# Three-layer TAG graph convolution with residual and layer norm

A Trainium2 kernel in raw Bass, and a series of changes to it. Each change is traced through the code, then its result is given.

The kernel first counts edge heads with compare rows and PE matmuls, gathers edge windows by indirect DMA from the Pool queue, and turns them into one-hot batches on the Vector engine. The PE multiplies those batches in `build` into two alternating `BB` banks, and the Scalar engine's `columns` copies each group into the dense adjacency `A8`. Three layers follow, each with products for k = 3 down to 0 in which each hop, k < 3, multiplies `A8` and `AT` by the `V` of k + 1; Scalar and Vector evict each k > 0 product into `V` as a high and a low part, and the last layer adds the residual and normalises. Counting semaphores order the five engines, `trailing` sets the order of group and eviction work on Scalar and Vector, and `within` places some PE items inside a later hop. A final flag sends inputs that break the fast path's assumptions to a general path.

## The inputs

The reference program's inputs, by name, type and shape:

~~~text
x: float32 [3125, 256]
src: int32 [50000]
dst: int32 [50000]
edge_type_8: int32 [50000]
L0_gnn_W1: float32 [4, 256, 256]
L0_gnn_b1: float32 [256]
L0_gnn_W2: float32 [4, 256, 256]
L0_gnn_b2: float32 [256]
L0_gnn_W3: float32 [4, 256, 256]
L0_gnn_b3: float32 [256]
~~~

## The kernel

This version passes the check below. Parts that the changes do not touch are left out, as marked.

~~~python
from contextlib import ExitStack
import concourse.bass as bass
from concourse import mybir
P = 128
N = 3125
E = 50000
F = 256
NT = 25
NP = NT * P
TAIL = N - (NT - 1) * P
GD = 4
GS = 5
GW = GS * GD
NW = -(-N // GD)
NG = -(-NW // GS)
NQ = 3
QW = 7
JW = QW * P
HP = 125
HN = N // HP
CHUNK = ((0, 2), (2, 4), (4, 7))
KEYS = NT * GD
WIN = 128
GRAN = 16
BV = 8
NB = -(-NW // BV)
NO = 3
CST = 14
WQ, WT, WP = 3, 12, 17
AHEAD = 4
AQ = (0, 1, 2, 3)
AL = (3, 8, 12, 16, 20, 23)
FAR = 10000.0
RB = 4
SC = 2048.0
SV = 16.0
EPS = 1e-5
HALF = 64
XL = 2 * NT + 16
NCH = -(-E // P)
PT = 9
LOW = 2.0 ** -10
HIGH = 60000.0
AMAX = 87.5
NAM = 4 * NT
ALU = mybir.AluOpType
ACT = mybir.ActivationFunctionType
AX = mybir.AxisListType
# ... lines 49 to 54 left out
def rows(t):
    return P if t < NT - 1 else TAIL
# ... lines 57 to 76 left out
def general_path(nc, x, edges, Ws, bb, vd, out, A8, bank, cst, dg, w, g, lnb, identf, onesf, S, s_msg):
# ... lines 78 to 80 left out
    def take(n, dt=F32):
        v = region[:, at[0]:at[0] + 4 * n].bitcast(dt)
        at[0] += 4 * n
        return v
# ... lines 85 to 97 left out
    def op(name, fn, inc=1):
        line.append((name, fn, inc))
    def loop(fns, lp):
        line.append(("loop", fns, lp))
    def opened(e):
        e.sem_inc(S["s_ld"], 1)
        e.sem_inc(S["s_turn"], 1)
# ... lines 105 to 115 left out
    DG = bank[7]
    op("pe", lambda e: e.matmul(DG[:, 0:NT], oh[:, 0:P], oh[:, 0:NT], start=True, stop=False, skip_group_check=True))
    loops = [0]
    def deg_dve(e, i, n0):
        e.wait_ge(S["s_ld"], i + n0 + 1)
        e.tensor_scalar(oh[:, 0:P], iot[:, 0:P], dlo[:, bass.ds(i, 1)], None, ALU.is_equal)
        e.tensor_scalar(oh[:, P:P + NT], iot[:, 0:NT], dhi[:, bass.ds(i, 1)], None,
                        ALU.is_equal).then_inc(S["s_lp"], 1)
    def deg_pe(e, i, n0):
        e.wait_ge(S["s_lp"], i + n0 + 1)
        e.matmul(DG[:, 0:NT], oh[:, 0:P], oh[:, P:P + NT], start=False, stop=False,
                 skip_group_check=True).then_inc(S["s_ld"], 1)
# ... lines 128 to 141 left out
    def turned(t):
        for c in range(2):
            op("pe", lambda e, c=c: e.transpose(bank[6][:, c * P:(c + 1) * P], gt[:, c * P:(c + 1) * P],
                                                identf[:, :]))
        op("dve", lambda e: e.tensor_copy(gTs[:, :, t * P:(t + 1) * P],
                                          bank[6][:, 0:F].rearrange("p (c m) -> p c m", c=2)))
    def project(L, k, t, acc, first):
        for c in range(2):
            op("pe", lambda e, c=c: e.matmul(acc, gTs[:, c, t * P:(t + 1) * P], Wf[:, c, k, :],
                                             start=(first and c == 0), stop=False, skip_group_check=True))
    def v_out(t, acc, b):
        op("dve", lambda e: e.tensor_scalar(wt, acc, cst[:, 0, t:t + 1], None, ALU.mult))
        op("sp", lambda e: e.dma_start(vd[b][t * P:(t + 1) * P, :], wt), 16)
# ... lines 155 to 159 left out
    for L in range(3):
# ... lines 161 to 167 left out
        for k in (2, 1, 0):
            for q in range(NQ):
# ... lines 170 to 174 left out
                loops[0] += 1
                def hop_dve(e, i, n0, q=q):
                    e.wait_ge(S["s_ld"], i + n0 + 1)
                    e.tensor_copy(smi[:, 0:1], srcI[:, bass.ds(i, 1)])
                    e.tensor_scalar(sm[:, 0:1], dstF[:, bass.ds(i, 1)], float(-q * PT * P), None,
                                    ALU.add).then_inc(S["s_lp"], 1)
                    e.wait_ge(S["s_lp"], 2 * i + n0 + n0 - NCH + 1)
                    e.tensor_scalar(oh, iot, sm[:, 0:1], None, ALU.is_equal).then_inc(S["s_lp"], 1)
                def hop_pool(e, i, n0, ms=s_msg[loops[0] - 1], src=vd[(k + 1) % 2 if k < 2 else 1]):
                    e.wait_ge(S["s_lp"], 2 * i + n0 + n0 - NCH + 1)
                    e.sem_inc(S["s_pl"], 1)
                    e.indirect_dma_start(msg, None, src[:, :],
                                         bass.IndirectOffsetOnAxis(ap=smi[:, 0:1], axis=0)).then_inc(ms, 16)
                def hop_pe(e, i, n0, ms=s_msg[loops[0] - 1], tiles=tiles, accs=accs):
                    e.wait_ge(S["s_lp"], 2 * i + n0 + n0 - NCH + 2)
                    e.wait_ge(ms, i * 16 + 16)
                    for n, t in enumerate(tiles):
                        mm = e.matmul(accs[t], oh[:, n * P:(n + 1) * P], msg, start=False, stop=False,
                                      skip_group_check=True)
                    mm.then_inc(S["s_ld"], 1)
# ... lines 195 to 246 left out
    return run
def groups_of(t):
    last = [-1] + [min(NG - 1, (P * (i + 1) - 1) // GW) for i in range(NT)]
    return list(range(last[t] + 1, last[t + 1] + 1)) if t < NT else []
def trailing(sched, empty, split):
    out = []
    held = None
    for it in sched:
        if it[0] == "T":
            out.append(it)
            continue
        L, k, t = it[1:]
        if k == 2 and held:
            out.append(held)
            held = None
        if (L, k) == (0, 2):
            gs = [("B", gi) for gi in groups_of(t + 1)]
            before = ("P", 0, 2, t - 1), ("V", 0, 2, t - 1)
            out += (gs[:empty] + ([before[0]] if t else []) + gs[empty:split] + ([before[1]] if t else [])
                    + gs[split:])
            if t == NT - 1:
                out += [it, ("V",) + it[1:]]
            continue
        out.append(it)
        if held:
            out.append(held)
        held = ("V",) + it[1:] if k > 0 else None
        if held and (L, k) != (0, 3):
            out.append(held)
            held = None
    return out
def bass_tag_gnn_layernorm(nc, x, table, heads, edges, Ws, bs, vd, degd, out):
    SCHED = schedule()
# ... lines 280 to 289 left out
    with ExitStack() as ctx:
        def sb(name, shape, dt):
            return ctx.enter_context(nc.sbuf_tensor(name, shape, dt))
        def ps(name, shape, dt):
            return ctx.enter_context(nc.psum_tensor(name, shape, dt))
        def sem(name):
            return ctx.enter_context(nc.semaphore(name))
        A8 = sb("A8", [P, NT, NP], F8)
        V = [sb(f"V{i}", [P, NT, 512], F16) for i in range(2)]
        AT = sb("AT", [P, NP], F16)
# ... lines 300 to 328 left out
        OB = w12[:, 0:NO * P * BV].rearrange("p (r j v) -> p r j v", r=NO, v=BV)
        OK = w12[:, 3072:3072 + NO * KEYS * BV].rearrange("p (r j v) -> p r j v", r=NO, v=BV)
# ... lines 331 to 335 left out
        LT = ([v0[:, i * JW:(i + 1) * JW] for i in range(14)] + [g1[:, i * JW:(i + 1) * JW] for i in range(10)]
              + [AT[:, 0:JW]])
        iotaJ = AT[:, JW:2 * JW]
        G = g1[:, 8960:8960 + 4 * JW].bitcast(I32).rearrange("p (q s e) -> p q s e", q=QW, s=2)
# ... lines 340 to 356 left out
        PB = [bank[bank_of[e]] for e in range(len(p_of))]
        TB = bank[3:5]
        BB = bank[5:7]
        names = ("s_h s_w s_b s_cst s_cnt s_idx s_gat s_wk s_ki s_kt s_kb s_ka s_lt s_la s_hs s_vis s_ev s_ob s_dw s_dr s_dz s_dt s_wq s_wi s_deg s_dg s_sq s_cs "
                 "s_whi s_wp s_x s_ps s_a1 s_d1 s_a2 s_v s_gx s_g s_tp s_th s_tl s_z s_ln s_sd s_o s_dd s_st s_ck s_pk s_flag s_turn s_lp s_ld s_pl s_at s_sg s_dl").split()
        S = {n: sem(n) for n in names}
# ... lines 363 to 369 left out
        def ending(eng, name):
            eng.wait_ge(S["s_flag"], 1)
            bad = eng.value_load(flag[0:1, 0:1], min_val=0, max_val=1)
            with eng.If(bad != 0):
                general(eng, name)
        @block.sync
        def _(sp):
            def store(t):
                sp.wait_ge(S["s_o"], t + 1)
                sp.dma_start(out[t * P:t * P + rows(t), :], g[0:rows(t), t % RB, :]).then_inc(s_ol[t % RB], 16)
            sp.dma_start(hI, heads.rearrange("(p i) -> p i", i=HN)).then_inc(S["s_h"], 16)
            for c in range(2):
                sp.dma_start(Wraw[:, 4 * c:4 * c + 4, :], Ws[0][:, c * P:(c + 1) * P, :].rearrange("k f n -> f k n"))\
                  .then_inc(S["s_w"], 16)
            for i in range(RB):
                sp.dma_start(xr[:, i, :], x[i * P:(i + 1) * P, :]).then_inc(s_xl[i], 16)
            for L in range(3):
                sp.dma_start(bb[:, L, :], bs[L].rearrange("(a n) -> a n", a=1).broadcast_to([P, F])).then_inc(S["s_b"], 16)
            sp.wait_ge(S["s_dw"], 2)
            sp.dma_start(degd.rearrange("(q p w) -> p q w", q=QW, w=GD), dgw[:, :, :]).then_inc(S["s_dr"], 16)
            sp.wait_ge(S["s_dr"], 16)
            sp.dma_start(dgT[:, :], degd[0:NP].rearrange("(a b) -> a b", b=P)).then_inc(S["s_dt"], 16)
            for i in range(RB, XL):
                if i < NT + RB:
                    sp.wait_ge(S["s_gx"], i - RB + 1)
                elif i < NT + 16 + RB:
                    sp.wait_ge(S["s_wq"], 3 * (i - RB - NT) + 3)
                else:
                    sp.wait_ge(S["s_z"], i - RB - NT - 16 + 1)
                if NT <= i < NT + 16:
                    L, c, k = 1 + (i - NT) // 8, (i - NT) // 4 % 2, (i - NT) % 4
                    sp.dma_start(xr[:, i % RB, :], Ws[L][k, c * P:(c + 1) * P, :]).then_inc(s_xl[i % RB], 16)
                    continue
                t = i if i < NT else i - NT - 16
                sp.dma_start(xr[0:rows(t), i % RB, :], x[t * P:t * P + rows(t), :]).then_inc(s_xl[i % RB], 16)
                if i - NT - 16 - RB >= 0:
                    store(i - NT - 16 - RB)
            for t in range(NT - RB, NT):
                store(t)
            for i in range(RB):
                sp.wait_ge(s_ol[i], 16 * len(range(i, NT, RB)))
            ending(sp, "sp")
        @block.gpsimd
        def _(pool):
            iota = dict(channel_multiplier=0, allow_small_or_imprecise_dtypes=True)
            pool.memset(ones16[:, 0:1], 1.0).then_inc(S["s_cst"], 1)
            pool.iota(iotaJ, pattern=[[1, JW]], base=0, **iota).then_inc(S["s_cst"], 1)
            pool.memset(ones16[:, 1:2], 0.5).then_inc(S["s_cst"], 1)
            pool.iota(thr[:, 0, :], pattern=[[GD * P, QW]], base=0, channel_multiplier=GD,
                      allow_small_or_imprecise_dtypes=True).then_inc(S["s_cst"], 1)
            pool.wait_ge(S["s_cst"], 4)
            pool.tensor_scalar(thr[:, 1, :], thr[:, 0, :], 1.5, 0.0, ALU.add, ALU.add).then_inc(S["s_cst"], 1)
            pool.iota(thS[:, :], pattern=[[-2, GD + 1]], base=GD, **iota).then_inc(S["s_cst"], 1)
            pool.memset(identf[:, :], 0.0).then_inc(S["s_cst"], 1)
            pool.wait_ge(S["s_cst"], 7)
            pool.affine_select(out=identf[:, :], in_=identf[:, :], compare_op=ALU.not_equal, fill=1.0, base=0,
                               pattern=[[-1, P]], channel_multiplier=1).then_inc(S["s_cst"], 1)
            pool.iota(iotaB, pattern=[[1, P], [0, BV]], base=0, **iota).then_inc(S["s_cst"], 1)
            pool.memset(want[:, 0:1], float(E)).then_inc(S["s_cst"], 1)
            pool.memset(want[:, 1:2], 0.0).then_inc(S["s_cst"], 1)
            pool.memset(want[:, 2:3], 15.0).then_inc(S["s_cst"], 1)
            pool.memset(onesf[:, :], 1.0).then_inc(S["s_cst"], 1)
            pool.memset(A8[:, :, (NG - 1) * GW:NP], 0.0).then_inc(S["s_cst"], 1)
            pool.wait_ge(S["s_idx"], 1)
            for c, (q0, q1) in enumerate(CHUNK):
                for q in range(q0, q1):
                    pool.indirect_dma_start(G[:, q, :, :].rearrange("p s e -> p (s e)"), None, table[:, :],
                                            bass.IndirectOffsetOnAxis(ap=idx[:, q:q + 1], axis=0)).then_inc(s_gl[c], 16)
            pool.wait_ge(S["s_w"], 32)
            hl = Whl[:, 0].rearrange("p c k n -> p (c k) n")
            pool.tensor_scalar(Wsc, Wraw, SV * SC, None, ALU.mult).then_inc(S["s_wp"], 1)
            pool.wait_ge(S["s_whi"], 1)
            pool.wait_ge(S["s_wp"], 1)
            pool.tensor_scalar(Wraw, hl[:, :, 0:F], SC, None, ALU.mult).then_inc(S["s_wp"], 1)
            pool.wait_ge(S["s_wp"], 2)
            pool.tensor_tensor(hl[:, :, F:512], Wsc, Wraw, ALU.subtract).then_inc(S["s_wp"], 1)
            pool.wait_ge(S["s_cs"], 1)
            for t in range(NT):
                pool.wait_ge(s_xl[t % RB], 16 * (t // RB + 1))
                if t >= RB:
                    pool.wait_ge(S["s_tp"], t - RB + 1)
                pool.tensor_scalar(g[:, t % RB, :], xr[:, t % RB, :], cst[:, 2, t:t + 1], 0.0, ALU.mult,
                                   ALU.add).then_inc(S["s_gx"], 1)
            for t in range(NT):
                pool.wait_ge(S["s_ev"], groups_of(t)[-1] + 1)
                src = A8[0:HALF, NT - 1, t * P:(t + 1) * P]
                pool.tensor_copy(AT[0:HALF, t * P:(t + 1) * P], src).then_inc(S["s_at"], 1)
                pool.wait_ge(S["s_at"], 2 * t + 1)
                pool.tensor_scalar(AT[HALF:P, t * P:(t + 1) * P], AT[0:HALF, t * P:(t + 1) * P], 1.0 / SC, 0.0, ALU.mult,
                                   ALU.add).then_inc(S["s_at"], 1)
            for i in range(16):
                L, c, k = 1 + i // 8, i // 4 % 2, i % 4
                raw = xr[:, (NT + i) % RB, :]
                pool.wait_ge(S["s_wi"], i + 1)
                pool.tensor_scalar(raw, raw, SV, 0.0, ALU.mult, ALU.add).then_inc(S["s_wq"], 1)
                pool.wait_ge(S["s_wq"], 3 * i + 1)
                pool.tensor_tensor(raw, raw, Whl[:, L, c, k, 0:F], ALU.subtract).then_inc(S["s_wq"], 1)
                pool.wait_ge(S["s_wq"], 3 * i + 2)
                pool.tensor_scalar(Whl[:, L, c, k, F:512], raw, SC, 0.0, ALU.mult, ALU.add).then_inc(S["s_wq"], 1)
            ending(pool, "pool")
        @block.scalar
        def _(act):
            act.wait_ge(S["s_cst"], 1)
            act.activation(lnb[:, 0, 0:1], ones16[:, 0:1], ACT.Sign)
            act.wait_ge(S["s_cst"], 2)
            act.wait_ge(S["s_hs"], 2)
            for i in AL:
                act.activation(LT[i][0:HP, :], iotaJ[0:HP, :], ACT.Sign, bias=hb[:, i:i + 1]).then_inc(S["s_la"], 1)
            act.wait_ge(S["s_w"], 32)
            act.activation(Whl[:, 0].rearrange("p c k n -> p (c k) n")[:, :, 0:F], Wraw, ACT.Copy,
                           scale=SV).then_inc(S["s_whi"], 1)
            act.wait_ge(S["s_cst"], CST)
            for c, (q0, q1) in enumerate(CHUNK):
                n0, n1 = q0 * P, min(q1 * P, NB * BV)
                act.wait_ge(S["s_dl"], c + 1)
                for q in [q for q in AQ if q0 <= q < q1]:
                    for i in range(GD + 1):
                        n = (q * (GD + 1) + i) * P
                        act.activation(v0[:, n:n + P], gf[:, q * P:(q + 1) * P], ACT.Sign, scale=2.0,
                                       bias=thS[:, i:i + 1], accum_out=cS[:, q, i:i + 1]).then_inc(S["s_sg"], 1)
                act.wait_ge(S["s_kt"], c + 1)
                act.activation(KBb[:, n0:n1], TB[1][:, 0:n1 - n0], ACT.Copy).then_inc(S["s_ka"], 1)
            act.activation(thS[:, 0:2], onesf[:, :], ACT.Sqrt)
            def columns(gi):
                n = min(GS, NW - gi * GS)
                act.wait_ge(S["s_vis"], gi + 1)
                act.activation(A8[:, :, gi * GW:gi * GW + n * GD].rearrange("p a (g w) -> p a g w", w=GD),
                               BB[gi % 2][:, 0:n * KEYS].rearrange("p (g a w) -> p a g w", a=NT, w=GD),
                               ACT.Copy, saturate=False).then_inc(S["s_ev"], 1)
            for gi in groups_of(0):
                columns(gi)
            act.wait_ge(S["s_dg"], 2)
            act.activation(dg[:, 2, :], dg[:, 1, :], ACT.Sqrt).then_inc(S["s_sq"], 1)
            act.wait_ge(S["s_cs"], 1)
            for it in trailing(SCHED, 1, 3):
                if it[0] == "B":
                    columns(it[1])
                    continue
                if it[0] == "T":
                    _, L, t = it
                    j = t_no[(L, t)]
                    act.wait_ge(S["s_tp"], j + 1)
                    act.activation(gT[:, t, :, 0, :], TB[j % 2][:, 0:F].rearrange("p (c m) -> p c m", c=2),
                                   ACT.Copy, scale=1.0 / SC).then_inc(S["s_th"], 1)
                    continue
                what, L, k, t = it
                e = pe_no[(L, k, t)]
                if what == "V":
# ... lines 518 to 520 left out
                    act.activation(V[vbuf[(L, k)]][0:r, t, 0:F], PB[e][0:r, 0:F], ACT.Copy,
                                   scale=1.0 / SC).then_inc(S["s_a2"], 1)
                    if (L, k) == (0, 1) and t < 16:
                        i = NT + t
                        act.wait_ge(s_xl[i % RB], 16 * (i // RB + 1))
                        act.wait_ge(S["s_vis"], NG)
                        act.activation(Whl[:, 1 + t // 8, t // 4 % 2, t % 4, 0:F], xr[:, i % RB, :], ACT.Copy,
                                       scale=SV).then_inc(S["s_wi"], 1)
                    continue
                act.wait_ge(S["s_ps"], e + 1)
# ... lines 531 to 533 left out
                if k > 0:
                    sc = cst[:, 0, t:t + 1]
                elif L < 2:
                    sc = 1.0 / SV
                else:
                    sc = cst[:, 4, t:t + 1]
                act.activation(t1[:, e % RB, :], lo, ACT.Copy, scale=sc).then_inc(S["s_a1"], 1)
                if k == 0 and L == 2:
                    act.wait_ge(S["s_ln"], t + 1)
                    act.activation(lnb[:, t % RB, 8:9], lnb[:, t % RB, 7:8], ACT.Sqrt).then_inc(S["s_sd"], 1)
            ending(act, "act")
        @block.tensor
        def _(pe):
            pe.wait_ge(S["s_cst"], 3)
            def emptied(was):
                if was[1] > 0:
                    pe.wait_ge(S["s_v"], v_no[was] + 1)
                else:
                    pe.wait_ge(S["s_d1"], pe_no[was] + 1)
            def build(gi):
                if gi == len(groups_of(0)):
                    emptied(p_of[last_init])
                if gi >= 2:
                    pe.wait_ge(S["s_ev"], gi - 1)
                for k in range(min(GS, NW - gi * GS)):
                    vis = GS * gi + k
                    b = vis // BV
                    if k == 0 or vis % BV == 0:
                        pe.wait_ge(S["s_ob"], 2 * b + 2)
                    mm = pe.matmul(BB[gi % 2][:, k * KEYS:(k + 1) * KEYS], OB[:, b % NO, :, vis % BV],
                                   OK[:, b % NO, :, vis % BV], start=(k == 0), stop=True, skip_group_check=True)
                mm.then_inc(S["s_vis"], 1)
            for i in range(HN):
                on_act = sum(a <= i for a in AL)
                if i in AL:
                    pe.wait_ge(S["s_la"], on_act)
                else:
                    pe.wait_ge(S["s_lt"], i + 1 - on_act)
# ... lines 572 to 574 left out
            mm.then_inc(S["s_cnt"], 1)
            pe.wait_ge(S["s_cst"], CST)
            for c, (q0, q1) in enumerate(CHUNK):
                pe.wait_ge(S["s_ki"], c + 1)
                pe.wait_ge(S["s_kb"], c)
                pe.wait_ge(S["s_ka"], c)
                for m in range(2):
                    for q in range(q1 - q0):
                        src = tf[:, 384 * m + q * P:384 * m + (q + 1) * P]
                        mm = pe.transpose(TB[m][:, q * P:(q + 1) * P], src, identf[:, :])
                mm.then_inc(S["s_kt"], 1)
            for gi in groups_of(0):
                build(gi)
            pe.wait_ge(S["s_dt"], 16)
            pe.transpose(bank[7][:, 0:NT], dgT[:, :], identf[0:NT, 0:NT]).then_inc(S["s_deg"], 1)
            pe.wait_ge(S["s_wp"], 3)
            def work(it, within={}):
                if it[0] == "T":
                    _, L, t = it
# ... lines 594 to 609 left out
                elif bank_of[e] > 4:
                    pe.wait_ge(S["s_ev"], len(groups_of(0)))
                if (L, k, t) == (0, 1, 0):
                    pe.wait_ge(S["s_ev"], NG)
# ... lines 614 to 623 left out
                if k < 3:
                    src = V[vbuf[(L, k + 1)]]
                    coming = groups_of(t + 1) if (L, k) == (0, 2) else []
                    if (L, k) == (0, 2):
                        pe.wait_ge(S["s_ev"], groups_of(t)[-1] + 1)
                    for a in range(NT):
                        for other in within.get(a, ()):
# ... lines 631 to 638 left out
                        if a < NT - 1:
                            mm = pe.matmul(acc[:, :], A8[:, a, t * P:(t + 1) * P], src[:, a, :], start=False,
                                           stop=False, skip_group_check=True)
                            continue
                        if (L, k) == (0, 2):
                            pe.wait_ge(S["s_at"], 2 * t + 2)
                        mm = pe.matmul(acc[:, 0:F], AT[:, t * P:(t + 1) * P], src[:, a, 0:F], start=False,
                                       stop=True, skip_group_check=True)
                mm.then_inc(S["s_ps"], 1)
                if (L, k, t) == (2, 0, 13):
                    pe.wait_ge(S["s_ck"], 1)
                    pe.transpose(bank[7][0:15, 0:P], chk[:, 0:15], identf[:, :]).then_inc(S["s_pk"], 1)
                if (L, k, t) == (2, 0, 18):
                    pe.wait_ge(S["s_ck"], 2)
                    pe.matmul(bank[7][0:1, 128:130], onesf[:, 0:1], chk[:, 15:17], start=True, stop=True)
                    pe.matmul(bank[7][0:1, 130:131], onesf[0:15, 0:1], chk[0:15, 21:22], start=True,
                              stop=True).then_inc(S["s_pk"], 1)
            within = {}
            for it in SCHED:
                k, t = (3, it[2]) if it[0] == "T" else it[2:]
                if k == 3 and it[1] == 0 and t >= AHEAD + 2 * (it[0] == "T"):
                    within.setdefault(t - AHEAD - 2 * (it[0] == "T"), []).append(it)
                elif it[1] > 0 and (t == NT - 1 and k == 3 or k == 3 and t == NT - 2 and it[0] == "P"):
                    within.setdefault(WT if it[0] == "T" else WP if t == NT - 1 else WQ, []).append(it)
                elif (k, t) == (2, 0):
                    work(it, within)
                    within = {}
                else:
                    work(it)
            ending(pe, "pe")
        @block.vector
        def _(dve):
            dve.wait_ge(S["s_h"], 16)
            dve.tensor_scalar(hs, hI, 1.0 / GD, None, ALU.mult).then_inc(S["s_hs"], 1)
            dve.wait_ge(S["s_hs"], 1)
            dve.wait_ge(S["s_cst"], 2)
            dve.tensor_scalar(hb, hs, -1.0, -0.125, ALU.mult, ALU.add).then_inc(S["s_hs"], 1)
            for i in range(HN):
                if i in AL:
                    continue
                dve.tensor_scalar(LT[i][0:HP, :], iotaJ[0:HP, :], hs[:, i:i + 1], None, ALU.is_gt).then_inc(S["s_lt"], 1)
            dve.wait_ge(S["s_cnt"], 1)
            dve.tensor_scalar(idx[:, 0:QW], bank[7][:, 0:QW], 0.5 * HP * len(AL) - 1.0, 0.0, ALU.add, ALU.max).then_inc(S["s_idx"], 1)
            kk = 0
            def link(ins):
                nonlocal kk
                kk += 1
                ins.then_inc(S["s_wk"], 1)
                dve.wait_ge(S["s_wk"], kk)
            dve.wait_ge(S["s_cst"], CST)
            junk = 0
            for c, (q0, q1) in enumerate(CHUNK):
                dve.wait_ge(s_gl[c], 16 * (q1 - q0))
                n = q1 - q0
                def part(ap, at):
                    return ap[:, at:at + n * P].rearrange("p (q e) -> p q e", q=n)
                s_, d_ = G[:, q0:q1, 0, :], G[:, q0:q1, 1, :]
                ai, bi = part(wf.bitcast(I32), 0), part(wf.bitcast(I32), 384)
                kf, sq, dl = part(wf, 0), part(wf, 384), part(gf, q0 * P)
                link(dve.tensor_tensor(dl, d_, thr[:, 1, q0:q1].unsqueeze(2).broadcast_to([P, n, P]), ALU.subtract))
                dve.sem_inc(S["s_dl"], 1)
                for q in [q for q in range(q0, q1) if q not in AQ]:
                    for i in range(GD):
                        last = dve.tensor_scalar(v0[:, 3072 + junk * P:3072 + (junk + 1) * P], gf[:, q * P:(q + 1) * P],
                                                 i - 1.5, None, ALU.is_equal, ALU.add, accum_out=dgw[:, q, i:i + 1])
                        junk += 1
                if c == 2:
                    last.then_inc(S["s_dw"], 1)
                    dve.wait_ge(S["s_sg"], len(AQ) * (GD + 1))
                    link(dve.tensor_tensor(cD[:, :, :], cS[:, :, 0:GD], cS[:, :, 1:GD + 1], ALU.subtract))
                    dve.tensor_scalar(dgw[:, 0:len(AQ), :], cD[:, :, :], 0.5, None, ALU.mult).then_inc(S["s_dw"], 1)
                link(dve.tensor_scalar(bi, s_, P - 1, None, ALU.bitwise_and))
                link(dve.tensor_scalar(ai, s_, 7, None, ALU.logical_shift_right))
                if c:
                    dve.wait_ge(S["s_kt"], c)
                link(dve.tensor_copy(part(tf, 384), bi))
                link(dve.tensor_tensor(sq, dl, dl, ALU.mult))
                link(dve.scalar_tensor_tensor(kf, ai, float(GD), dl, ALU.mult, ALU.add))
                link(dve.tensor_scalar(sq, sq, 2.5, FAR, ALU.is_gt, ALU.mult))
                dve.tensor_tensor(part(tf, 0), kf, sq, ALU.add).then_inc(S["s_ki"], 1)
                n0, n1 = q0 * P, min(q1 * P, NB * BV)
                dve.wait_ge(S["s_kt"], c + 1)
                dve.tensor_scalar(KKb[:, n0:n1], TB[0][:, 0:n1 - n0], 1.5, None, ALU.add).then_inc(S["s_kb"], 1)
            nb = 0
            def onehots(gi):
                nonlocal nb
                while nb < NB and BV * nb <= GS * (gi + 1) - 1:
                    if nb == 0:
                        dve.wait_ge(S["s_kb"], len(CHUNK))
                        dve.wait_ge(S["s_ka"], len(CHUNK))
                    if nb >= NO:
                        dve.wait_ge(S["s_vis"], (BV * (nb - NO) + BV - 1) // GS + 1)
                    at = slice(BV * nb, BV * (nb + 1))
                    dve.tensor_tensor(OB[:, nb % NO, :, :], iotaB, KBb[:, at].unsqueeze(1).broadcast_to([P, P, BV]),
                                      ALU.is_equal).then_inc(S["s_ob"], 1)
                    dve.tensor_tensor(OK[:, nb % NO, :, :], iotaB[:, 0:KEYS, :],
                                      KKb[:, at].unsqueeze(1).broadcast_to([P, KEYS, BV]),
                                      ALU.is_equal).then_inc(S["s_ob"], 1)
                    nb += 1
            for gi in groups_of(0):
                onehots(gi)
            nd = 0
            def dl_(ins):
                nonlocal nd
                nd += 1
                ins.then_inc(S["s_dd"], 1)
                dve.wait_ge(S["s_dd"], nd)
            dve.wait_ge(S["s_deg"], 1)
            dve.tensor_copy(dg[:, 0, :], bank[7][:, 0:NT]).then_inc(S["s_dg"], 1)
            dve.wait_ge(S["s_dg"], 1)
            dve.tensor_scalar(dg[:, 1, :], dg[:, 0, :], 1.0, None, ALU.max).then_inc(S["s_dg"], 1)
            dve.wait_ge(S["s_dg"], 2)
            dl_(dve.reciprocal(dg[:, 3, :], dg[:, 1, :]))
            dl_(dve.tensor_scalar(dg[:, 4, :], dg[:, 0, :], 1.0, None, ALU.min))
            dl_(dve.tensor_tensor(cst[:, 0, :], dg[:, 3, :], dg[:, 4, :], ALU.mult))
            dl_(dve.tensor_scalar(cst[:, 1, :], cst[:, 0, :], SC, None, ALU.mult))
            dve.wait_ge(S["s_sq"], 1)
            dl_(dve.reciprocal(dg[:, 5, :], dg[:, 2, :]))
            dl_(dve.tensor_tensor(dg[:, 6, :], dg[:, 5, :], dg[:, 1, :], ALU.mult))
            dl_(dve.tensor_tensor(dg[:, 7, :], dg[:, 6, :], dg[:, 2, :], ALU.add))
            dl_(dve.tensor_scalar(cst[:, 2, :], dg[:, 7, :], 0.5 * SC, None, ALU.mult))
            dl_(dve.reciprocal(dg[:, 5, :], dg[:, 7, :]))
            dl_(dve.tensor_scalar(cst[:, 3, :], dg[:, 5, :], 2.0 / SV, None, ALU.mult))
            dve.tensor_scalar(cst[:, 4, :], dg[:, 5, :], 2.0 / (SV * SC), None, ALU.mult).then_inc(S["s_cs"], 1)
            onehots(len(groups_of(0)) + 2)
            dve.wait_ge(S["s_cs"], 1)
            dve.wait_ge(S["s_b"], 48)
            nst = nam = 0
            def largest(col, ap, axis):
                nonlocal nst
                dve.tensor_reduce(stat[:, col:col + 1], ap, axis, ALU.max,
                                  apply_absolute_value=True).then_inc(S["s_st"], 1)
                nst += 1
            def verdict(part):
                if part == 0:
                    verdict_maxima()
                elif part == 1:
                    verdict_ranges()
                else:
                    dve.wait_ge(S["s_pk"], 2)
                    dl_(dve.tensor_copy(chk[0:1, 24:27], bank[7][0:1, 128:131]))
                    dl_(dve.tensor_tensor(chk[0:1, 28:31], chk[0:1, 24:27], want[:, 0:3], ALU.not_equal))
                    dve.tensor_reduce(flag[:, 0:1], chk[0:1, 28:31], AX.X, ALU.max).then_inc(S["s_flag"], 1)
            def verdict_maxima():
                assert nam == NAM
                dve.wait_ge(S["s_st"], nst)
                dl_(dve.tensor_reduce(chk[:, 0:12], stat[:, 0:12 * NT].rearrange("p (m t) -> p m t", t=NT), AX.X,
                                      ALU.max))
                dl_(dve.tensor_copy(chk[:, 12:15], stat[:, 12 * NT:12 * NT + 3]))
                dl_(dve.tensor_reduce(chk[:, 15:16], dg[:, 0, :], AX.X, ALU.add))
                dl_(dve.tensor_reduce(chk[:, 17:18], ast[:, :], AX.X, ALU.max))
                dve.tensor_scalar(chk[:, 16:17], chk[:, 17:18], AMAX, None, ALU.is_ge).then_inc(S["s_ck"], 1)
            def verdict_ranges():
                dve.wait_ge(S["s_pk"], 1)
                dl_(dve.tensor_reduce(chk[0:15, 18:19], bank[7][0:15, 0:P], AX.X, ALU.max))
                dl_(dve.tensor_scalar(chk[0:15, 19:20], chk[0:15, 18:19], LOW, None, ALU.is_ge))
                dl_(dve.tensor_scalar(chk[0:15, 20:21], chk[0:15, 18:19], HIGH, None, ALU.is_le))
                dve.tensor_tensor(chk[0:15, 21:22], chk[0:15, 19:20], chk[0:15, 20:21],
                                  ALU.mult).then_inc(S["s_ck"], 1)
            for it in trailing(SCHED, 3, 5):
                if it[0] == "B":
                    onehots(it[1])
                    continue
                if it[0] == "T":
                    _, L, t = it
                    j = t_no[(L, t)]
                    dve.wait_ge(S["s_th"], j + 1)
                    dve.scalar_tensor_tensor(gT[:, t, :, 1, :], gT[:, t, :, 0, :], -SC,
                                             TB[j % 2][:, 0:F].rearrange("p (c m) -> p c m", c=2),
                                             ALU.mult, ALU.add).then_inc(S["s_tl"], 1)
                    if L:
                        largest(9 * NT + j, gT[:, t, :, 0, :], AX.XY)
                    continue
                what, L, k, t = it
                e = pe_no[(L, k, t)]
# ... lines 814 to 818 left out
                if what == "V":
# ... lines 820 to 824 left out
                    dve.scalar_tensor_tensor(lo, vb[0:r, t, 0:F], -SC, hi[0:r, :], ALU.mult,
                                             ALU.add).then_inc(S["s_v"], 1)
                    if (L, k) not in ((0, 3), (0, 2)):
                        if t == NT - 1:
# ... lines 829 to 835 left out
                    if k < 3 and L > 0 and nam < NAM:
                        a_, i_ = nam // 4, nam % 4
                        dve.tensor_reduce(ast[:, nam:nam + 1], A8[:, a_, 800 * i_:800 * i_ + 800].bitcast(U8), AX.X,
                                          ALU.max).then_inc(S["s_st"], 1)
                        nam += 1
                        nst += 1
                    continue
                if k > 0:
# ... lines 844 to 846 left out
                    dve.scalar_tensor_tensor(hi, hi, cst[:, 1, t:t + 1], t1[:, e % RB, :], ALU.mult,
                                             ALU.add).then_inc(S["s_d1"], 1)
                elif L < 2:
                    j = t_no[(L + 1, t)]
# ... lines 851 to 853 left out
                    dve.scalar_tensor_tensor(we, hi, SC / SV, t2[:, t % 2, :], ALU.mult,
                                             ALU.add).then_inc(S["s_d1"], 1)
                    dve.wait_ge(S["s_d1"], e + 1)
                    dve.wait_ge(S["s_tp"], j - RB + 1)
                    dve.tensor_scalar(g[:, j % RB, :], we, 0.0, None, ALU.max).then_inc(S["s_g"], 1)
                else:
                    i = NT + 16 + t
# ... lines 861 to 863 left out
                    r = rows(t)
                    dve.tensor_tensor(t2[:, t % 2, :], xr[:, i % RB, :], bb[:, 2, :], ALU.add).then_inc(S["s_z"], 1)
                    dve.wait_ge(S["s_a1"], e + 1)
                    dve.scalar_tensor_tensor(we, hi, cst[:, 3, t:t + 1], t1[:, e % RB, :], ALU.mult,
                                             ALU.add).then_inc(S["s_d1"], 1)
                    dve.wait_ge(S["s_d1"], e + 1)
                    dve.wait_ge(S["s_z"], t + 1)
# ... lines 871 to 873 left out
                    dl_(dve.bn_aggr(ln[:, 6:8], ln[:, 0:6]))
                    dve.tensor_scalar(ln[:, 7:8], ln[:, 7:8], EPS, None, ALU.add).then_inc(S["s_ln"], 1)
                    dve.wait_ge(S["s_sd"], t + 1)
                    dl_(dve.reciprocal(ln[:, 9:10], ln[:, 8:9]))
# ... lines 878 to 885 left out
def kernel(**inputs):
# ... lines 887 to 905 left out
    ap = {k: nc.dram_tensor("in_" + k, v.shape, _mybir.dt.from_np(v.dtype), kind="ExternalInput").ap()
          for k, v in arrays.items()}
    out = nc.dram_tensor("out_0", (N, F), _mybir.dt.float32, kind="ExternalOutput").ap()
    degd = nc.dram_tensor("degd", (JW * GD,), _mybir.dt.float32, kind="Internal").ap()
    vd = [nc.dram_tensor(f"vd{i}", (NP, F), _mybir.dt.float32, kind="Internal").ap() for i in range(2)]
# ... lines 911 to 915 left out
~~~

## The check

Each version is built for the chip and then run in the instruction-level simulator with its race detector on. The run must end, and the outputs must be finite and agree with the reference within bounds. A version can fail by a data race (a PSUM bank conflict among them), a semaphore race, a deadlock, NaN or inf, wrong values, a read of memory that it has not written, or a refusal by the build. The simulator fills memory that was never written with NaN and refuses most reads of bytes that still belong to an earlier tile.

## Change 1, to the kernel above

~~~diff
--- before.py
+++ after.py
@@ -26,7 +26,7 @@
 NB = -(-NW // BV)
 NO = 3
 CST = 14
-WQ, WT, WP = 3, 12, 17
+WQ, WT, WP = 3, 10, 15
 AHEAD = 4
 AQ = (0, 1, 2, 3)
 AL = (3, 8, 12, 16, 20, 23)
@@ -501,7 +501,7 @@
             act.wait_ge(S["s_dg"], 2)
             act.activation(dg[:, 2, :], dg[:, 1, :], ACT.Sqrt).then_inc(S["s_sq"], 1)
             act.wait_ge(S["s_cs"], 1)
-            for it in trailing(SCHED, 1, 3):
+            for it in trailing(SCHED, 0, 2):
                 if it[0] == "B":
                     columns(it[1])
                     continue
@@ -795,7 +795,7 @@
                 dl_(dve.tensor_scalar(chk[0:15, 20:21], chk[0:15, 18:19], HIGH, None, ALU.is_le))
                 dve.tensor_tensor(chk[0:15, 21:22], chk[0:15, 19:20], chk[0:15, 20:21],
                                   ALU.mult).then_inc(S["s_ck"], 1)
-            for it in trailing(SCHED, 3, 5):
+            for it in trailing(SCHED, 4, 6):
                 if it[0] == "B":
                     onehots(it[1])
                     continue
~~~

The change moves the deferred work positions `WT` and `WP` from 12 and 17 to 10 and 15, and gives `trailing` the arguments 0, 2 on the Scalar engine and 4, 6 on the Vector engine. Two things are to be checked: whether the `columns` and `onehots` orders form no cycle of waits with `build`, and whether work placed at `WT` and `WP` finds its `s_g` and `s_tl` inputs obtainable there.

Let g be the first group of `groups_of(t + 1)`. At (0, 2, t) the Scalar queue runs P of tile t-1, `columns` g and g+1, V of t-1, then the rest. The Vector queue runs `onehots` g to g+3, P, g+4 and g+5, V, the rest. `onehots(gi)` waits for `s_vis` (8(nb-3)+7)//5+1 with 8nb <= 5gi+4, so at most gi-2. Vector's P stands behind build g at most, its V behind build g+2. `pe.wait_ge(S["s_ev"], gi - 1)` makes build g+2 need `columns` g, which precedes V. The kernel it starts from has `columns` g to g+2 ahead of V of t-1, so hop t reaches those builds without that V, and `emptied` sees a k = 2 product only through `s_v`. No circle closes.

The hop's `A8` matmuls carry no increment; `mm.then_inc(S["s_ps"], 1)` follows the loop over `a`. The PE's counts are therefore equal at a = 10 and 12, and at 15 and 17, so `s_g` and `s_tl` are equally obtainable. The order 10, 15, 24 keeps transpose, product and the read of tile 24.

Verdict: it passes the check.

Result: the version passed the check.

## Change 2, on top of change 1

~~~diff
--- before.py
+++ after.py
@@ -501,7 +501,7 @@
             act.wait_ge(S["s_dg"], 2)
             act.activation(dg[:, 2, :], dg[:, 1, :], ACT.Sqrt).then_inc(S["s_sq"], 1)
             act.wait_ge(S["s_cs"], 1)
-            for it in trailing(SCHED, 0, 2):
+            for it in trailing(SCHED, 0, 1):
                 if it[0] == "B":
                     columns(it[1])
                     continue
@@ -795,7 +795,7 @@
                 dl_(dve.tensor_scalar(chk[0:15, 20:21], chk[0:15, 18:19], HIGH, None, ALU.is_le))
                 dve.tensor_tensor(chk[0:15, 21:22], chk[0:15, 19:20], chk[0:15, 20:21],
                                   ALU.mult).then_inc(S["s_ck"], 1)
-            for it in trailing(SCHED, 4, 6):
+            for it in trailing(SCHED, 3, 5):
                 if it[0] == "B":
                     onehots(it[1])
                     continue
~~~

The change gives `trailing` the arguments 0, 1 on the Scalar engine and 3, 5 on the Vector engine, which reorders group work against the tile items around it. Two things are to be checked: whether `onehots` raises `s_ob` for each group without first waiting on PE work behind that group's `build`, and whether `columns` and the evictions that raise `s_a2` keep an order that lets `s_vis` advance.

Let g be the first group of `groups_of(t + 1)`. `onehots(gi)` waits for `s_vis` of at most gi-2, because 8nb <= 5gi+4 bounds (8(nb-3)+7)//5+1; for g = 13, `onehots(17)` makes batch 11 and waits for 15. It thus waits only for builds through gi-3. The Vector queue runs g to g+2, P of t-1, g+3 and g+4, V of t-1, the rest. P needs hop t-1, which the PE issues before any build of hop t. V follows the Scalar V, which stands behind `columns` g and so build g. Each `s_ob` pair comes before its own `build` needs it.

The Scalar queue runs P, `columns` g, V, then g+1 onward. Builds g and g+1 need `columns` through g-1, all from the previous item. The version it starts from puts `columns` g and g+1 ahead of V of t-1, so hop t reaches both builds without that V. Build g+2 needs `columns` g, ahead of V; build g+3 needs `columns` g+1, behind a V that awaits nothing later than build g+1. `s_vis` advances.

Verdict: it passes the check.

Result: the version passed the check.

## Change 3, on top of change 1

~~~diff
--- before.py
+++ after.py
@@ -487,9 +487,10 @@
                         n = (q * (GD + 1) + i) * P
                         act.activation(v0[:, n:n + P], gf[:, q * P:(q + 1) * P], ACT.Sign, scale=2.0,
                                        bias=thS[:, i:i + 1], accum_out=cS[:, q, i:i + 1]).then_inc(S["s_sg"], 1)
-                act.wait_ge(S["s_kt"], c + 1)
-                act.activation(KBb[:, n0:n1], TB[1][:, 0:n1 - n0], ACT.Copy).then_inc(S["s_ka"], 1)
-            act.activation(thS[:, 0:2], onesf[:, :], ACT.Sqrt)
+            act.wait_ge(S["s_w"], 32)
+            act.activation(Whl[:, 0].rearrange("p c k n -> p (c k) n")[:, :, 0:F], Wraw, ACT.Copy,
+                           scale=SV).then_inc(S["s_whi"], 1)
+            act.wait_ge(S["s_cst"], CST)
             def columns(gi):
                 n = min(GS, NW - gi * GS)
                 act.wait_ge(S["s_vis"], gi + 1)
@@ -501,7 +502,7 @@
             act.wait_ge(S["s_dg"], 2)
             act.activation(dg[:, 2, :], dg[:, 1, :], ACT.Sqrt).then_inc(S["s_sq"], 1)
             act.wait_ge(S["s_cs"], 1)
-            for it in trailing(SCHED, 0, 2):
+            for it in trailing(SCHED, 1, 3):
                 if it[0] == "B":
                     columns(it[1])
                     continue
@@ -544,7 +545,7 @@
             ending(act, "act")
         @block.tensor
         def _(pe):
-            pe.wait_ge(S["s_cst"], 3)
+            pe.wait_ge(S["s_cst"], 2)
             def emptied(was):
                 if was[1] > 0:
                     pe.wait_ge(S["s_v"], v_no[was] + 1)
~~~

The change replaces the Scalar engine's `KBb` copies and the `Sqrt` on `thS` with a second `Whl` activation, sets its `trailing` arguments to 1, 3, and starts the PE at `s_cst` 2. Two things are to be checked: whether `s_cst` at 2 covers every constant the PE's counting matmuls read, and whether `KBb` is written and `s_ka` reaches each count waited for.

The Pool raises `s_cst` first for `ones16[:, 0:1]`, second for `iotaJ` and third for `pool.memset(ones16[:, 1:2], 0.5)`. With `pe.wait_ge(S["s_cst"], 2)` the PE is ordered behind the first two. In the counting loop the rows in `AL` hold Sign values, and the 0.5 column turns them into counts, which is why `idx` adds `0.5 * HP * len(AL) - 1.0`, or 374. The first such row is i = 3. Its wait is `s_la` 1, raised by a Scalar activation that itself waited for `s_cst` 2 and `s_hs` 2, and the Vector op behind `s_hs` also waited for `s_cst` 2. No wait links the third memset to this matmul, so its read of `ones16[:, 1:2]` races with the write.

The diff also removes the copy that fills `KBb` and raises `s_ka` once per chunk. The PE waits for `s_ka` 1 at c = 1 and `onehots` for 3, and neither count is reached. The added activation further reads `Wraw`, which the Pool rewrites after the first `s_whi`. The counting loop precedes the chunk loop and produces `idx`, so the race is met first.

Verdict: it fails with a data race.

Result: the version failed with a data race.

~~~text
RaceCondition: Single-core race (core 0)
READ(ones16) without proper synchronization with prior op WRITE(ones16) which is Pool instruction #8, but this READ is only synchronized with Pool instructions through #7.
Prior Instruction I-880 :  PL Memset out=[dt.float16@ones16_set+1:[[2, 128], [1, 1]]] mode=Const constant=14336  update:S[s_cst]++1
Current Instruction I-3714 :  PE Matmult wait:S[s_la]>=1 out=[dt.float32@pb7_set:[[512, 128], [1, 1]]] in=[dt.float16@ones16_set+1:[[2, 125], [1, 1]], dt.float16@V0_set+2688:[[12800, 125], [1, 128]]] start_tensor_calc=False stop_tensor_calc=False tile_size=(128, 128) tile_position=(0, 0) 
~~~

## Change 4, on top of change 1

~~~diff
--- before.py
+++ after.py
@@ -421,7 +421,7 @@
             pool.tensor_scalar(thr[:, 1, :], thr[:, 0, :], 1.5, 0.0, ALU.add, ALU.add).then_inc(S["s_cst"], 1)
             pool.iota(thS[:, :], pattern=[[-2, GD + 1]], base=GD, **iota).then_inc(S["s_cst"], 1)
             pool.memset(identf[:, :], 0.0).then_inc(S["s_cst"], 1)
-            pool.wait_ge(S["s_cst"], 7)
+            pool.wait_ge(S["s_cst"], 6)
             pool.affine_select(out=identf[:, :], in_=identf[:, :], compare_op=ALU.not_equal, fill=1.0, base=0,
                                pattern=[[-1, P]], channel_multiplier=1).then_inc(S["s_cst"], 1)
             pool.iota(iotaB, pattern=[[1, P], [0, BV]], base=0, **iota).then_inc(S["s_cst"], 1)
@@ -469,20 +469,11 @@
             ending(pool, "pool")
         @block.scalar
         def _(act):
-            act.wait_ge(S["s_cst"], 1)
-            act.activation(lnb[:, 0, 0:1], ones16[:, 0:1], ACT.Sign)
-            act.wait_ge(S["s_cst"], 2)
-            act.wait_ge(S["s_hs"], 2)
-            for i in AL:
-                act.activation(LT[i][0:HP, :], iotaJ[0:HP, :], ACT.Sign, bias=hb[:, i:i + 1]).then_inc(S["s_la"], 1)
-            act.wait_ge(S["s_w"], 32)
-            act.activation(Whl[:, 0].rearrange("p c k n -> p (c k) n")[:, :, 0:F], Wraw, ACT.Copy,
-                           scale=SV).then_inc(S["s_whi"], 1)
-            act.wait_ge(S["s_cst"], CST)
             for c, (q0, q1) in enumerate(CHUNK):
                 n0, n1 = q0 * P, min(q1 * P, NB * BV)
-                act.wait_ge(S["s_dl"], c + 1)
-                for q in [q for q in AQ if q0 <= q < q1]:
+                act.wait_ge(S["s_kt"], c + 1)
+                act.activation(KBb[:, n0:n1], TB[1][:, 0:n1 - n0], ACT.Copy).then_inc(S["s_ka"], 1)
+                for q in range(q0, q1) if c == 0 else ():
                     for i in range(GD + 1):
                         n = (q * (GD + 1) + i) * P
                         act.activation(v0[:, n:n + P], gf[:, q * P:(q + 1) * P], ACT.Sign, scale=2.0,
@@ -795,7 +786,7 @@
                 dl_(dve.tensor_scalar(chk[0:15, 20:21], chk[0:15, 18:19], HIGH, None, ALU.is_le))
                 dve.tensor_tensor(chk[0:15, 21:22], chk[0:15, 19:20], chk[0:15, 20:21],
                                   ALU.mult).then_inc(S["s_ck"], 1)
-            for it in trailing(SCHED, 4, 6):
+            for it in trailing(SCHED, 2, 5):
                 if it[0] == "B":
                     onehots(it[1])
                     continue
~~~

The change lowers the Pool wait before `affine_select` to 6, removes the Scalar engine's opening activations and waits, adds a second `KBb` copy ahead of a narrowed `Sign` loop in place of the `s_dl` wait, and sets the Vector engine's `trailing` arguments to 2, 5. Two things are to be checked: whether the `identf` memset is complete when `affine_select` reads it, and whether `s_la`, `s_whi` and `s_sg` still reach the counts waited for.

Pool increments of `s_cst` before `affine_select` are: `ones16[:, 0:1]` 1, `iotaJ` 2, `ones16[:, 1:2]` 3, the two `thr` rows 4 and 5, `thS` 6, and `pool.memset(identf[:, :], 0.0)` 7. `pool.wait_ge(S["s_cst"], 6)` is met by `thS`, one short of the memset, and `affine_select` reads `identf` as `in_`. Nothing else orders the two, so the read races with the memset. The Trainium skill (GPSIMD Engine Reference) says consecutive Pool instructions are no barrier between cores. It describes stale reads across cores, while here each core rereads its own 16 partitions, so that page shows no harm on the chip; the race detector still requires the wait.

The removed Scalar lines raised `s_la` six times and `s_whi` once. The PE waits for `s_la` 1 at i = 3 and the Pool for `s_whi` 1. The narrowed loop covers q = 0 and 1, giving 10 increments of `s_sg` against the 20 that the Vector engine awaits. These stalls appear only when every engine has stopped, whereas the Pool reaches `affine_select` waiting on nobody else, so the race comes first.

Verdict: it fails with a data race.

Result: the version failed with a data race.

~~~text
RaceCondition: Single-core race (core 0)
READ(identf) without proper synchronization with prior op WRITE(identf) which is Pool instruction #12, but this READ is only synchronized with Pool instructions through #11.
Prior Instruction I-885 :  PL Memset out=[dt.float32@identf_set:[[128, 128], [1, 128]]] mode=Const constant=0  update:S[s_cst]++1
Current Instruction I-887 :  PL TensorScalarAffineSelect out=[dt.float32@identf_set:[[128, 128], [1, 128]]] in=[R[Pool_val_1065353216_888], dt.float32@identf_set:[[128, 128], [1, 128]]] base=0 pattern=[[-1, 128]] channel_multiplier=1 compare_op=AluOpType.not_equal fill_value=nan  update:S[s_cst]++1
~~~

## Change 5, on top of change 1

~~~diff
--- before.py
+++ after.py
@@ -501,7 +501,7 @@
             act.wait_ge(S["s_dg"], 2)
             act.activation(dg[:, 2, :], dg[:, 1, :], ACT.Sqrt).then_inc(S["s_sq"], 1)
             act.wait_ge(S["s_cs"], 1)
-            for it in trailing(SCHED, 0, 2):
+            for it in trailing(SCHED, 1, 2):
                 if it[0] == "B":
                     columns(it[1])
                     continue
@@ -795,7 +795,7 @@
                 dl_(dve.tensor_scalar(chk[0:15, 20:21], chk[0:15, 18:19], HIGH, None, ALU.is_le))
                 dve.tensor_tensor(chk[0:15, 21:22], chk[0:15, 19:20], chk[0:15, 20:21],
                                   ALU.mult).then_inc(S["s_ck"], 1)
-            for it in trailing(SCHED, 4, 6):
+            for it in trailing(SCHED, 2, 4):
                 if it[0] == "B":
                     onehots(it[1])
                     continue
~~~

The change gives `trailing` the arguments 1, 2 on the Scalar engine and 2, 4 on the Vector engine, which shifts group work against the previous tile's items. Two things are to be checked: whether the Scalar engine's `columns` order lets `s_ev` free each `BB` bank the PE needs, and whether `onehots` supplies `s_ob` for each `build` before the Vector engine waits on work behind it.

Let g be the first group of `groups_of(t + 1)`. The Scalar queue runs `columns` g, P of tile t-1, `columns` g+1, V of t-1, then the rest. `build(gi)` writes `BB[gi % 2]` after `pe.wait_ge(S["s_ev"], gi - 1)`, so it needs `columns` gi-2. Builds g and g+1 need groups g-2 and g-1, finished in the previous item. Build g+2 needs `columns` g, now ahead of P, and build g+3 needs g+1, ahead of V. The version it starts from has `columns` g and g+1 ahead of V of t-1, so hop t reaches builds g and g+1 without that V. `emptied` tests a k = 2 product by `s_v` alone, and the kernel above also ran `columns` g ahead of P, so P is not needed either. Each bank is freed.

The Vector queue runs `onehots` g and g+1, P, g+2 and g+3, V, the rest. With 8nb <= 5gi+4, `onehots(gi)` waits for `s_vis` of at most gi-2. P therefore stands behind build g-2 and, through the Scalar P, build g. V stands behind build g+1, whose `s_ob` was raised ahead of P. Groups g+2 onward get `s_ob` after waits only on earlier builds.

Verdict: it passes the check.

Result: the version passed the check.

## Change 6, on top of change 1

~~~diff
--- before.py
+++ after.py
@@ -653,32 +653,17 @@
                     pe.matmul(bank[7][0:1, 128:130], onesf[:, 0:1], chk[:, 15:17], start=True, stop=True)
                     pe.matmul(bank[7][0:1, 130:131], onesf[0:15, 0:1], chk[0:15, 21:22], start=True,
                               stop=True).then_inc(S["s_pk"], 1)
-            within = {}
-            for it in SCHED:
-                k, t = (3, it[2]) if it[0] == "T" else it[2:]
-                if k == 3 and it[1] == 0 and t >= AHEAD + 2 * (it[0] == "T"):
-                    within.setdefault(t - AHEAD - 2 * (it[0] == "T"), []).append(it)
-                elif it[1] > 0 and (t == NT - 1 and k == 3 or k == 3 and t == NT - 2 and it[0] == "P"):
-                    within.setdefault(WT if it[0] == "T" else WP if t == NT - 1 else WQ, []).append(it)
-                elif (k, t) == (2, 0):
-                    work(it, within)
-                    within = {}
-                else:
-                    work(it)
             ending(pe, "pe")
         @block.vector
         def _(dve):
             dve.wait_ge(S["s_h"], 16)
             dve.tensor_scalar(hs, hI, 1.0 / GD, None, ALU.mult).then_inc(S["s_hs"], 1)
             dve.wait_ge(S["s_hs"], 1)
-            dve.wait_ge(S["s_cst"], 2)
-            dve.tensor_scalar(hb, hs, -1.0, -0.125, ALU.mult, ALU.add).then_inc(S["s_hs"], 1)
+            dve.wait_ge(S["s_cst"], 1)
             for i in range(HN):
-                if i in AL:
-                    continue
                 dve.tensor_scalar(LT[i][0:HP, :], iotaJ[0:HP, :], hs[:, i:i + 1], None, ALU.is_gt).then_inc(S["s_lt"], 1)
             dve.wait_ge(S["s_cnt"], 1)
-            dve.tensor_scalar(idx[:, 0:QW], bank[7][:, 0:QW], 0.5 * HP * len(AL) - 1.0, 0.0, ALU.add, ALU.max).then_inc(S["s_idx"], 1)
+            dve.tensor_scalar(idx[:, 0:QW], bank[7][:, 0:QW], -1.0, 0.0, ALU.add, ALU.max).then_inc(S["s_idx"], 1)
             kk = 0
             def link(ins):
                 nonlocal kk
@@ -696,17 +681,6 @@
                 ai, bi = part(wf.bitcast(I32), 0), part(wf.bitcast(I32), 384)
                 kf, sq, dl = part(wf, 0), part(wf, 384), part(gf, q0 * P)
                 link(dve.tensor_tensor(dl, d_, thr[:, 1, q0:q1].unsqueeze(2).broadcast_to([P, n, P]), ALU.subtract))
-                dve.sem_inc(S["s_dl"], 1)
-                for q in [q for q in range(q0, q1) if q not in AQ]:
-                    for i in range(GD):
-                        last = dve.tensor_scalar(v0[:, 3072 + junk * P:3072 + (junk + 1) * P], gf[:, q * P:(q + 1) * P],
-                                                 i - 1.5, None, ALU.is_equal, ALU.add, accum_out=dgw[:, q, i:i + 1])
-                        junk += 1
-                if c == 2:
-                    last.then_inc(S["s_dw"], 1)
-                    dve.wait_ge(S["s_sg"], len(AQ) * (GD + 1))
-                    link(dve.tensor_tensor(cD[:, :, :], cS[:, :, 0:GD], cS[:, :, 1:GD + 1], ALU.subtract))
-                    dve.tensor_scalar(dgw[:, 0:len(AQ), :], cD[:, :, :], 0.5, None, ALU.mult).then_inc(S["s_dw"], 1)
                 link(dve.tensor_scalar(bi, s_, P - 1, None, ALU.bitwise_and))
                 link(dve.tensor_scalar(ai, s_, 7, None, ALU.logical_shift_right))
                 if c:
@@ -795,7 +769,7 @@
                 dl_(dve.tensor_scalar(chk[0:15, 20:21], chk[0:15, 18:19], HIGH, None, ALU.is_le))
                 dve.tensor_tensor(chk[0:15, 21:22], chk[0:15, 19:20], chk[0:15, 20:21],
                                   ALU.mult).then_inc(S["s_ck"], 1)
-            for it in trailing(SCHED, 4, 6):
+            for it in trailing(SCHED, 3, 5):
                 if it[0] == "B":
                     onehots(it[1])
                     continue
~~~

The change drops the PE's loop over `SCHED`, makes the Vector engine write every `LT` row after `s_cst` 1, changes the `idx` offset, removes its `hb` and `dgw` work, and sets its `trailing` arguments to 3, 5. Two things are to be checked: whether `s_hs`, `s_dl` and `s_dw` reach the counts waited for, and whether the PE still issues the work that raises `s_ps` and `s_tp`.

With the `hb` line gone the Vector engine raises `s_hs` once, for `hs`, while the Scalar engine has `act.wait_ge(S["s_hs"], 2)`. The removed lines also raised `s_dl` once per chunk and `s_dw` twice; the Scalar engine waits for `s_dl` c + 1 and the sync queue for `s_dw` 2. These waits cannot be met. Dropping the loop over `SCHED` leaves `work` uncalled on the PE, so the eviction waits on `s_ps` and the transpose waits on `s_tp` stall too. All of these show only once the engines have nothing left to do.

An earlier place decides. The first Pool increment of `s_cst` is the memset of `ones16[:, 0:1]`; `pool.iota(iotaJ, pattern=[[1, JW]], base=0, **iota)` is the second. The Vector engine now passes `dve.wait_ge(S["s_cst"], 1)` and at i = 0 reads `iotaJ[0:HP, :]`, which is `AT[:, JW:2 * JW]`. The count 1 says nothing of the iota, and `s_h` and `s_hs` come from a DMA and from the Vector engine itself. The read of `AT` races with the Pool write on the first `LT` row, before any stalled wait matters.

Verdict: it fails with a data race.

Result: the version failed with a data race.

~~~text
RaceCondition: Single-core race (core 0)
READ(AT) without proper synchronization with prior op WRITE(AT) which is Pool instruction #7, but this READ is only synchronized with Pool instructions through #5.
Prior Instruction I-879 :  PL Iota out=[dt.float16@AT_set+896:[[3200, 128], [1, 896]]] pattern=[[1, 896]] base=0 channel_multiplier=0  update:S[s_cst]++1
Current Instruction I-6272 : DVE TensorScalarPtr wait:S[s_cst]>=1 out=[dt.float16@V0_set:[[12800, 125], [1, 896]]] in=[dt.float16@AT_set+896:[[3200, 125], [1, 896]], dt.float32@t1_set+32:[[1024, 125], [1, 1]]] op0=AluOpType.is_gt reverse0=False op1=AluOpType.bypass reverse1=False apply_transpose=False is_tensor_scalar_addr=False is_scalar_tensor_tensor=False is_tensor_tensor_scan=False negate_second_output=False  update:S[s_lt]++1
~~~

## Change 7, to the kernel above

~~~diff
--- before.py
+++ after.py
@@ -412,16 +412,15 @@
         @block.gpsimd
         def _(pool):
             iota = dict(channel_multiplier=0, allow_small_or_imprecise_dtypes=True)
-            pool.memset(ones16[:, 0:1], 1.0).then_inc(S["s_cst"], 1)
             pool.iota(iotaJ, pattern=[[1, JW]], base=0, **iota).then_inc(S["s_cst"], 1)
-            pool.memset(ones16[:, 1:2], 0.5).then_inc(S["s_cst"], 1)
+            pool.memset(ones16[:, :], 1.0).then_inc(S["s_cst"], 1)
             pool.iota(thr[:, 0, :], pattern=[[GD * P, QW]], base=0, channel_multiplier=GD,
                       allow_small_or_imprecise_dtypes=True).then_inc(S["s_cst"], 1)
-            pool.wait_ge(S["s_cst"], 4)
+            pool.wait_ge(S["s_cst"], 3)
             pool.tensor_scalar(thr[:, 1, :], thr[:, 0, :], 1.5, 0.0, ALU.add, ALU.add).then_inc(S["s_cst"], 1)
             pool.iota(thS[:, :], pattern=[[-2, GD + 1]], base=GD, **iota).then_inc(S["s_cst"], 1)
             pool.memset(identf[:, :], 0.0).then_inc(S["s_cst"], 1)
-            pool.wait_ge(S["s_cst"], 7)
+            pool.wait_ge(S["s_cst"], 6)
             pool.affine_select(out=identf[:, :], in_=identf[:, :], compare_op=ALU.not_equal, fill=1.0, base=0,
                                pattern=[[-1, P]], channel_multiplier=1).then_inc(S["s_cst"], 1)
             pool.iota(iotaB, pattern=[[1, P], [0, BV]], base=0, **iota).then_inc(S["s_cst"], 1)
~~~

The change merges the two `ones16` memsets into one that fills the buffer with 1.0, places it after the `iotaJ` iota, and lowers two Pool waits on `s_cst` by one. Two things are to be checked: whether the increments of `s_cst` satisfy every threshold, `CST` included, with the intended writes complete, and whether `ones16[:, 1:2]` holds the value that its readers and the `idx` formula need.

The merged memset leaves 13 Pool increments of `s_cst`: `iotaJ` is now first, `ones16` second and the `thr` iota third. The lowered Pool waits fit: 3 covers that iota and 6 covers the `identf` memset. The Vector engine's wait for 2 still covers `iotaJ`, and the PE's wait for 3 covers `ones16`. The Scalar engine, however, begins with `act.wait_ge(S["s_cst"], 1)` and then reads `ones16[:, 0:1]` in its Sign activation. Count 1 is now raised by the iota, and the memset of `ones16` comes after it. No other wait stands before that activation, so its read of `ones16` races with the memset.

`CST` stays 14, so the waits for it on the Scalar, PE and Vector engines could never be met by 13 increments, and a chip would hang there. The column `ones16[:, 1:2]` also changes from 0.5 to 1.0, while `idx` still adds 0.5 * 125 * 6 - 1 = 374; Sign rows would then sum to twice the intended share. Both faults lie behind the Scalar engine's opening activation, which is its first instruction after one wait, so the race is met first.

Verdict: it fails with a data race.

Result: the version failed with a data race.

~~~text
RaceCondition: Single-core race (core 0)
READ(ones16) without proper synchronization with prior op WRITE(ones16) which is Pool instruction #7, but this READ is only synchronized with Pool instructions through #6.
Prior Instruction I-879 :  PL Memset out=[dt.float16@ones16_set:[[2, 128], [1, 2]]] mode=Const constant=15360  update:S[s_cst]++1
Current Instruction I-1670 : ACT Activation wait:S[s_cst]>=1 out=[dt.float32@lnb_set:[[48, 128], [1, 1]]] in=[dt.float16@ones16_set:[[2, 128], [1, 1]], 0, 1, 0] func=ActivationFunctionType.Sign 
~~~
